# A change to a kernel

A Trainium2 kernel in Tile. Each change is traced through the code before it is run; then its result is given, and at the end why.

## The inputs

From the reference program:

~~~python
kernel_name = 'mk_gnn_preln_d1_gnn_r8_1a4c0d'
_drawn_inputs = setup_inputs
def setup_inputs(seed: int=0):
    np.random.seed(seed)
    _w = jnp.asarray
    def _rec_inputs():
        import jax
        import jax.numpy as jnp
        _gk = jax.random.key(seed)
        x = -0.0005121 + 1.001 * jax.random.normal(jax.random.fold_in(_gk, 1), (6250, 64), jnp.float32)
        _s = jax.random.randint(jax.random.fold_in(_gk, 2), (100000,), 0, 6250, jnp.int32)
        _d = jax.random.randint(jax.random.fold_in(_gk, 3), (100000,), 0, 6250, jnp.int32)
        _loop = jnp.arange(6250, dtype=jnp.int32)
        src = jnp.concatenate([_s, _d, _loop])
        dst = jnp.concatenate([_d, _s, _loop])
        _o = jnp.argsort(dst, stable=True)
        src = src[_o]
        dst = dst[_o]
        edge_attr_64 = -8.16379e-05 + 0.999858 * jax.random.normal(jax.random.fold_in(_gk, 12), (206250, 64), jnp.float32)
        return (x, src, dst, edge_attr_64)
    x, src, dst, edge_attr_64 = _rec_inputs()
    def _L0_gnn_setup():
        import jax, jax.numpy as jnp
        import numpy as np
        N_NODES = 6250
        N_EDGES = 200000
        HID = 64
        key = jax.random.key(seed)
        ks = jax.random.split(key, 8)
        node_feat = jax.random.normal(ks[0], (N_NODES, HID), dtype=jnp.float32)
        edge_feat = jax.random.normal(ks[1], (N_EDGES, HID), dtype=jnp.float32)
        src = jax.random.randint(ks[2], (N_EDGES,), 0, N_NODES, dtype=jnp.int32)
        dst = jax.random.randint(ks[3], (N_EDGES,), 0, N_NODES, dtype=jnp.int32)
        s1 = 1.0 / np.sqrt(HID)
        s2 = 1.0 / np.sqrt(2 * HID)
        W1 = jax.random.uniform(ks[4], (HID, 2 * HID), jnp.float32, -s1, s1)
        b1 = jax.random.uniform(ks[5], (2 * HID,), jnp.float32, -s1, s1)
        W2 = jax.random.uniform(ks[6], (2 * HID, HID), jnp.float32, -s2, s2)
        b2 = jax.random.uniform(ks[7], (HID,), jnp.float32, -s2, s2)
        return {'node_feat': node_feat, 'edge_feat': edge_feat, 'src': src, 'dst': dst, 'W1': W1, 'b1': b1, 'W2': W2, 'b2': b2}
    _L0_gnn_all = _L0_gnn_setup()
    _L0_gnn_in = {k: v for k, v in _L0_gnn_all.items() if k in ('W1', 'b1', 'W2', 'b2')}
    del _L0_gnn_all
    return {'x': x, 'src': src, 'dst': dst, 'edge_attr_64': edge_attr_64, 'L0_gnn_W1': _L0_gnn_in['W1'], 'L0_gnn_b1': _L0_gnn_in['b1'], 'L0_gnn_W2': _L0_gnn_in['W2'], 'L0_gnn_b2': _L0_gnn_in['b2']}
def setup_inputs(seed=0):
    import zlib
    import numpy as np
    out = dict(_drawn_inputs(seed))
    spreads = {}
    factors = {'L0_gnn_b1': 7.07, 'L0_gnn_b2': 3.761}
    for name, (base, spread) in spreads.items():
        noise = np.random.default_rng([zlib.crc32(name.encode()), seed]).standard_normal(out[name].shape)
        drawn = base * np.exp(spread * noise) if base else spread * noise
        out[name] = jnp.asarray(drawn.astype(out[name].dtype))
    for name, factor in factors.items():
        out[name] = (out[name] * factor).astype(out[name].dtype)
    return out
~~~

## The kernel

This version passes the check below. Parts that the changes do not touch are left out, as marked.

~~~python
import struct
from contextlib import ExitStack
import concourse.bass as bass
import concourse.tile as tile
from concourse import mybir
from concourse.bass import ds
from concourse.masks import make_identity
from concourse._compat import with_exitstack
F32 = mybir.dt.float32
BF16 = mybir.dt.bfloat16
I32 = mybir.dt.int32
I16 = mybir.dt.int16
U8 = mybir.dt.uint8
F8 = mybir.dt.float8e5
F32R = mybir.dt.float32r
AF = mybir.ActivationFunctionType
OP = mybir.AluOpType
AX = mybir.AxisListType
PSUM = bass.MemoryType.PSUM
P = 128
N = 6250
E = 206250
D = 64
HID = 128
EPS = 1e-5
NP = 126
J = 8
G = -(-E // (P * J))
GN = 256
GB = 2
W = 42
CN = 42
JQ = 4
JP = 3
CT = JQ * JP
CE = CT * P
CQ = JP * P
QS = (0, 9, 20, 24)
WQ = 18
QP = 32
assert WQ <= QP and JQ * QP == 128 and QS[-1] + WQ == CN
WR = 64
WR_BITS = 6
ACOLS = N + W + WR
GP = 20
GA = G - GP
EA = GA * P * J
JL = 4
assert (E - (G - 1) * P * J) <= P * JL and J % JL == 0
HI = 49
LO_BITS = 7
DST_BITS = 13
V = 3
SLOTS = 127
NX = 14
BT = 84
BN = V * BT
NW = 23
SB = 3
ST = 6
STEPS = BT // ST
FRESH = 8
SC = ST * V
TURNS = (13, 8, 3)
TURN = ((0, "k"), (1, "0"), (2, "1"), (2, "v"), (3, "p"))
SPLITS = (10, 15, 17)
CLEARS = (61, 47, 33, 19, 18)
# ... lines 68 to 83 stand in the diff
WPC = 64
TILES = (NW - 1) * BT + BTL
NWIN = TILES - NX
NS = NWIN * V
IC = -(-NWIN // P)
PC = -(-IC // 2)
FAR = 16383
NC = NS // CN
CV = CN // V
assert NC * CN == NS and BN % CN == 0 and CV * V == CN and NX == CV
RC = P // JQ
NT = -(-NC // RC)
L1 = 256
NR = GN * P * J // L1 // P
Q1 = 64
QA = Q1 + P
assert Q1 % 32 == 0 and Q1 + 96 <= GA < QA
DUMP = N + 2
A8 = 8
WS = 4
WL = 2
WE = 4
MARK = 0x4300
DIGIT_BITS = 0x4200
ONE = 0x3c
TOP = 0x60
HOTS = 3
ROWS = 3
EB = 36
HT = 18
R = 7 * EB
assert EB % HT == 0 and HT % ST == 0 and 32 * WS == P and 32 * WL >= HI and STEPS % 2 == 0 and FRESH % 2 == 0
HEAD_US = 1.7
STEP_US = 1.04
GATHER_US = 2.0
WORDS_US = 1.7
LAND_US = 4.0
NEED_P = N - 31 * GP - 6
OPENING_US = 8.0
def four_bytes(byte):
    return struct.unpack("<f", bytes([byte] * 4))[0]
@with_exitstack
def gnn_kernel(ctx: ExitStack, tc: tile.TileContext, x, src_t, dst_t, dst_g, edge, w1, b1, w2, b2, out):
    nc = tc.nc
    start = [b * BN - (NX * V if b > SB else 0) for b in range(NW)] + [NS]
    while start[-1] < N:
        start.append(min(start[-1] + BN, N))
    NB = len(start) - 1
    pairs = [(start[b + 1] - start[b]) // 2 for b in range(NB)]
    assert max(pairs) == NP and 2 * sum(pairs) == N
    def nodes(b):
        return start[b + 1] - start[b]
    def columns_of_block(b):
        return BN if b < NW - 1 else BTL * V
    def block_of(n):
        b = min(n // STEPS, NW - 1)
        return b, n - b * STEPS
    consts = ctx.enter_context(tc.tile_pool(name="consts", bufs=1))
    dram = ctx.enter_context(tc.tile_pool(name="dram", bufs=1, space=bass.MemoryType.DRAM))
    ps = ctx.enter_context(tc.tile_pool(name="ps", bufs=2, space=PSUM))
    work = ctx.enter_context(tc.tile_pool(name="work", bufs=2))
    small = ctx.enter_context(tc.tile_pool(name="small", bufs=1))
    table = dram.tile([HI * P, D], F32, name="table")
    packed = dram.tile([QA * P * J, 1], I32, name="packed")
    packed_1 = dram.tile([(Q1 + 1) * P * J, 1], I32, name="packed_1")
    agg = consts.tile([P, ACOLS], F32, name="sums")
    h2 = consts.tile([P, HI, 2 * D], F32R, name="h2")
    kq = consts.tile([P, 2, R, 2, 2], BF16, name="kq")
    kv = consts.tile([P, R, 2, 2], BF16, name="kv")
    hotb = consts.tile([P, HOTS, HT, (WS + WL) * A8], I32, name="hotb")
    late = ctx.enter_context(tc.tile_pool(name="late", bufs=1))
    pools = [tc.tile_pool(name=n, bufs=1, reuse_waits="tile") for n in ("lists", "other")]
    pr = pools[0].__enter__()
    order = tc.manual_schedule()
    order.__enter__()
    firsts_i = small.tile([P, NR], I32, name="firsts_i")
    nc.sync.dma_start(firsts_i.unsqueeze(2), dst_g.rearrange("q h (r k) -> q (h r) k", k=L1)[:, :, 0:1])
    src = pr.tile([P, GA * J], I32, name="src")
    dstn = pr.tile([P, 2, P * J], I32, name="dstn")
    dst_rows = dst_g.rearrange("q h k -> (q h) k")
# ... lines 164 to 179 left out
    starts = small.tile([1, NT * RC], F32, name="starts")
# ... lines 181 to 213 left out
    for k, of in enumerate((1.0 - W, 0.5, WQ - 0.5)):
        nc.gpsimd.memset(edge_w[:, k:k + 1], of)
    needed = small.tile([1, GP], F32, name="needed")
    nc.gpsimd.iota(needed, pattern=[[31, GP]], base=NEED_P, channel_multiplier=0,
                   allow_small_or_imprecise_dtypes=True)
# ... lines 219 to 275 left out
    pf = ps.tile([P, IC], F32, tag="po", name="pf", bufs=1)
# ... lines 277 to 302 left out
        at = rows_at + i * L1 if i < 11 else squares_at + (i - 11) * L1
# ... lines 304 to 314 left out
    rel = consts.tile([P, NT * RC, JQ, JP], BF16, name="rel")
# ... lines 316 to 320 left out
    cols = small.tile([P, NT + 1], F32, name="cols")
    cols_i = small.tile([P, NT], I32, name="cols_i")
# ... lines 323 to 330 left out
    def chunk_rows(c0, c1):
        px = known.pop(("s", c0))
# ... lines 333 to 342 left out
    def chunk_columns(t0, t1, tag="po", bufs=1):
        px = ps.tile([P, NT + 1], F32, tag=tag, name="pcols", bufs=bufs)
        quarters = known.pop(("q", t0))
        rows = [(t, quarters[:, (t - t0) * RC:(t - t0 + 1) * RC, :]) for t in range(t0, t1)]
        if t0 == 0:
            rows.append((NT, row_n))
        for t, of in rows:
            nc.tensor.matmul(px[:, t:t + 1], of.rearrange("o c q -> o (c q)"), ones[0:1, 0:1], start=True, stop=True)
        known["t", t0] = px
    def chunk_index(t0, t1):
        px = known.pop(("t", t0))
        nc.vector.tensor_copy(cols_i[:, t0:t1], px[:, t0:t1])
        nc.vector.tensor_scalar(cols[:, t0:t1], px[:, t0:t1], -float(CN), float(CN * EA), op0=OP.mult, op1=OP.add)
        if t0 == 0:
            nc.vector.tensor_copy(cols[:, NT:], px[:, NT:])
# ... lines 358 to 362 left out
    def chunk_nodes(t):
        dst = dsts.pop(t)
        relq = dst.bitcast(F32)
        nc.vector.tensor_scalar(relq, dst, cols[:, NT:], float(CN * RC * t), op0=OP.subtract, op1=OP.subtract)
        nc.vector.scalar_tensor_tensor(relq, iota_q, cols[:, t:t + 1], relq, op0=OP.subtract, op1=OP.max)
        known["n", t] = relq
    def chunk_turn(t):
        relq = known.pop(("n", t)).rearrange("r (p k) -> r k p", k=JP)
        pt = ps.tile([P, JP, P], F32, tag="po", name="pdst", bufs=1)
# ... lines 372 to 378 left out
    for b in range(NW):
# ... lines 380 to 383 left out
    of_block = [[u for u, unit in enumerate(units) if unit[0] == b] for b in range(NW)]
# ... lines 385 to 395 left out
            feats[u][k] = work.tile([P, CT, D], F32, name="feat", bufs=FEATS)
# ... lines 397 to 410 left out
    def chunk_sum(u, c):
        _, _, n, i = units[u]
        at = (i * GB + c) * D
        for k in range(JP):
            for q in range(JQ):
                j = q * JP + k
                nc.tensor.matmul(bank[q * QP:q * QP + WQ, at:at + D], hot_of[u][:, c, j, :], feats[u][c][:, j, :],
                                 start=(k == 0), stop=(k == JP - 1))
        for k in range(c, c + 1 if c < n - 1 else GB):
            load_chunk(u + FEATS // GB, k)
    def take_sums(b):
        n = sum(units[u][2] for u in of_block[b]) * D
# ... lines 423 to 434 left out
    def chunk_place(u):
# ... lines 436 to 446 left out
    def add_sums():
        for g, pa in to_add:
            done_at[g] = max(made)
            to = agg[:, ds(bases.pop(g), W)]
# ... lines 451 to 458 left out
    def sum_group(g, tiles):
        b = g % GB
        pa = bank[:, 512 - GB * W:].rearrange("p (b w) -> p b w", b=GB)[:, b, :]
        hot = hot_g.pop(g)
# ... lines 463 to 468 left out
        to_add.append((g, sum_p))
# ... lines 470 to 489 left out
    def norm_var(k):
        h0, h1 = thirds[k]
        nc.vector.tensor_reduce(var[:, h0:h1], squares.pop(k), AX.X, OP.add)
# ... lines 493 to 508 left out
        at = squares_at + 4 * L1 + h0 * D
# ... lines 510 to 513 left out
    def split_lower(k):
        h0, h1 = thirds[k]
        nc.vector.tensor_tensor(h2[:, h0:h1, D:], xh[:, h0:h1], uppers.pop(k), op=OP.subtract)
# ... lines 517 to 560 left out
        part, of = slice(e * P * JL // J, (e + 1) * P * JL // J), slice((G - 1) * J + e * JL, (G - 1) * J + (e + 1) * JL)
# ... lines 562 to 579 left out
    def unpack(i0, n, p, base, checked):
        words = words_of.pop(i0)[:p, :n]
# ... lines 582 to 620 left out
    def turn_values(i, p):
        code = unpacked.pop(i)
        pw = ps.tile([P, 512], F32, tag="po", name="pw", bufs=1)[:, :2 * P].rearrange("s (i k) -> s i k", k=2)
# ... lines 624 to 632 left out
    def key_copies(i, q, cols):
        pk = turned["k", i] if q == 0 else turned.pop(("k", i))
        for a, n, at in in_ring(cols):
# ... lines 636 to 639 left out
    def value_powers(i, cols):
        pw = turned.pop(("v", i))
        for a, n, at in in_ring(cols):
# ... lines 643 to 667 left out
        pn = ps.tile([P, IC], F32, tag="po", name="pnext", bufs=1)
# ... lines 669 to 671 left out
    def second_flags():
        ends, pn = flags["ends"], flags.pop("next")
# ... lines 674 to 678 left out
        prk = ps.tile([P, IC], F32, tag="po", name="prk", bufs=1)
# ... lines 680 to 684 left out
    def second_picks():
        flag, ends, prk = flags["flag"], flags["ends"], flags.pop("rank")
        fl = small.tile([P, 4, IC], F32, name="fl")
        rank = fl[:, 0, :]
        of = fl[:, 1:4, :].rearrange("p a i -> p i a")
# ... lines 690 to 698 left out
        pick, of = flags["pick"], flags["of"]
        px = ps.tile([P, 3], F32, tag="po", name="pxn", bufs=1)
# ... lines 701 to 703 left out
    def second_found():
        px = flags.pop("found")
# ... lines 706 to 711 left out
    def second_turn():
        pn = ps.tile([P, NX], F32, tag="po", name="psecond", bufs=1)
        nc.tensor.matmul(pn[:1, :], flags.pop("nodes"), ident[:NX, :NX], start=True, stop=True)
        flags["turned"] = pn
    def second_nodes():
        nc.vector.tensor_scalar(second_n, flags.pop("turned")[:1, :], float(DUMP), float(DUMP), op0=OP.add, op1=OP.min)
    def second_fetch():
        queue.insert(0, (WORDS_US / 2, lambda: fetch_words(2 * PC, 1, NX, [flags.pop("i")[:, :]])))
# ... lines 720 to 724 left out
        over = ps.tile([P, 512], F32, tag="po", name="over", bufs=1)[:, :GP * J]
# ... lines 726 to 731 left out
        over = ps.tile([P, 512], F32, tag="po", name="over", bufs=1)[:, :m]
# ... lines 733 to 740 left out
        pb = ps.tile([P, 3], F32, tag="po", name="pb", bufs=1)
# ... lines 742 to 744 left out
    def limits_found():
        pb = known.pop("b")
# ... lines 747 to 758 left out
        at = work.tile([P, EB, 2, A8], BF16, name="at", bufs=1)
        of = work.tile([P, EB, 2, WE], BF16, name="of", bufs=1)
# ... lines 761 to 773 left out
        at, of = codes[j * HT // EB]
# ... lines 775 to 782 left out
    def count(n):
# ... lines 784 to 791 left out
        of = pc.bitcast(U8).rearrange("p (m h k) -> p h m k", h=WPC, k=4)
        for u, v, c in ring_runs(b, s * SC, s * SC + m * V):
            to = ring[:, :, c:c + v - u].rearrange("p h (m k) -> p h m k", k=V)
            u, v = u // V - s * ST, v // V - s * ST
            ends = (0, FIRST, own) if b < NW - 1 and s == STEPS - 2 else (0, own)
            for h, z in zip(ends, ends[1:]):
# ... lines 798 to 806 left out
    after = consts.tile([P, HI * D], F32, tag="x", name="after")
    XB = 4
    spare = {}
    at = [0]
# ... lines 811 to 814 left out
    kept = [(b, min(b + XB, NW), b // XB % 2) for b in range(0, NW, XB)] + [(NW, NB, 2)]
    xs = [cut(n * 2 * D)[:NP].rearrange("p (b k d) -> p b k d", b=n, k=2) for n in (XB, XB, NB - NW)]
# ... lines 817 to 821 left out
    hids.append(spare["by_node"][:, :BN])
    hots_p = [cut(J * W) for _ in range(GB)]
    hids.append(hots_p[0][:, :BN])
    spare["hotp"] = [a.rearrange("p (j w) -> p j w", j=J) for a in hots_p]
    SECONDS = [(SB + 1) * STEPS + FRESH + 1 + 4 * k for k in range(-(-NX // 2))]
    def add_products(b):
        pv = pvs.pop(b)
# ... lines 829 to 847 left out
        b0, b1, slot = kept[g]
        assert all(b in stored for k in range(g) if kept[k][2] == slot for b in range(*kept[k][:2]))
# ... lines 850 to 860 left out
        b0, b1, slot = kept[g]
# ... lines 862 to 868 left out
    def mlp_hidden(b, k=0):
        n = start[b + 1] - start[b]
        made[b >= NW] = start[b + 1]
# ... lines 872 to 877 left out
        po = ps.tile([P, 2, D], F32, tag="pc" if k else "po", name="po", bufs=2 if k else 1)
# ... lines 879 to 881 left out
    def mlp_add(b):
        assert b in biased
        y = xs_of[b][:pairs[b]]
        nc.vector.tensor_tensor(y, outs.pop(b)[:pairs[b]], y, op=OP.add)
# ... lines 886 to 898 left out
    def fetch_h(g):
        if g not in parts_of:
            load_h(g)
        for j in range(tiles_of(g)):
            queue.append((GATHER_US, lambda j=j: gather(
                parts_of[g][:, j, :], table[:, :], src_p[:, (g - GA) * J + j:(g - GA) * J + j + 1], OP.add)))
        queue.append((0.0, lambda: fetched.setdefault(g, pool[0])))
    fetched = {}
    def pool_until(us):
        while queue and pool[0] <= us:
            cost, f = queue.pop(0)
            pool[0] += cost
            f()
    def features_h(g):
        read_bases(g, 1)
        sum_group(g, parts_of.pop(g))
        if g + ROWS < G:
            fetch_h(g + ROWS)
    fetch_pair(0)
    for i in range(4, 11):
        fetch_row(i)
    seek(2, 2)
    norm_var(0)
    for i in range(11, IC):
        fetch_row(i)
    src_turn(1)
    norm_var(1)
    firstp = small.tile([1, GP], F32, name="firstp")
    nc.vector.tensor_copy(firstp, firstp_i[:, GA % 2:])
    pe = ps.tile([P, GP], F32, tag="po", name="pe", bufs=1)
    nc.tensor.matmul(pe, ones[0:1, :], firstp, start=True, stop=True)
    seek(4, 2)
    set_by_scalar(fixed[:, :, :WS * A8], four_bytes(ONE))
    seek(6, 1)
    nc.scalar.activation(row2, pe, AF.Copy)
    src_copy(1)
    for f in unpack_pair(0):
        f()
    turn(0, P, columns(0))
    place(2, 5)
    chunk_starts(0, 2 * RC, "pc", 2)
    norm_mean(2)
    norm_center(2)
    src_merge(1)
    everything = packed.rearrange("(q k) o -> q (k o)", k=P * J)
    nc.sync.dma_start(everything[Q1:], dstn[:, 1])
    nc.sync.dma_start(everything[:Q1], dstn[:Q1, 0])
    for g in range(GA, GA + 2):
        load_h(g)
    encode(0)
    rows_of_tiles(0)
    pools[0].__exit__(None, None, None)
    ring = ctx.enter_context(pools[1]).tile([P, HI, (STEPS + FRESH) * SC], F32R, name="ring")
    norm_var(2)
    seek(7, 4)
    norm_root()
    chunk_rows(0, 2 * RC)
    chunk_quarters(0, 2)
    rows_of_tiles(1)
    chunk_columns(0, 2, "pc", 2)
    chunk_index(0, 2)
    fetch_dst(0)
    fetch_dst(1)
    fetch_pair(2)
    seek(11, 2)
    norm_scale()
    for k in range(3):
        norm_h(k)
    src_hi = late.tile([P, GP * J], I32, tag="part", name="src_hi")
    table_rows(src_p, src_hi)
    load(0)
    for g in range(GA + 2, GA + ROWS):
        load_h(g)
    load(1)
    load(2)
    before = {
        2: [lambda: [fetch_h(g) for g in range(GA, GA + ROWS)], lambda: seek(13, 2)],
        5: [lambda: chunk_nodes(0)],
        6: [lambda: chunk_turn(0), lambda: place(7, 8)],
        18: [find_groups],
        87: [lambda: chunk_starts(2 * RC, NC)],
        89: [lambda: chunk_rows(2 * RC, NC)],
        90: [lambda: chunk_quarters(2, NT)],
        93: [lambda: chunk_columns(2, NT)],
        95: [lambda: chunk_index(2, NT)],
        100: [lambda: outside(0), lambda: outside(1)],
        (NW - 1) * STEPS + 2: [limits],
        (NW - 1) * STEPS + 4: [limits_found],
    }
    for k, n in enumerate(CLEARS):
        before.setdefault(n, []).append(lambda k=k: clear(k, len(CLEARS)))
    for n in range(2 * RP):
        before.setdefault(106 + 14 * n, []).append(lambda n=n: inside_rel(n))
    for k in range(3):
        before.setdefault(SPLITS[k], []).append(lambda k=k: split_upper(k))
        before.setdefault(SPLITS[k] + 1, []).append(lambda k=k: split_lower(k))
    for n, f in zip(SECOND, (second_ends, second_flags, second_ranks, second_picks, second_words, second_found, second_fetch, second_turn, second_nodes)):
        before.setdefault(n, []).append(f)
    def deadline(c):
        return c // EB * EB // ST - EB // ST + AHEAD - 1
    turns = {}
    tops = {}
    def encoded(n):
        return ((n - AHEAD) * ST // EB + 2) * EB
    def unpack_later(n, f):
        fs = []
        before.setdefault(n, []).append(lambda: fs.extend(f()))
        for k in range(4):
            before.setdefault(n + k, []).append(lambda k=k: fs[k]())
    def turn_later(n, i, p, cols):
        for k, f in TURN:
            (turns if f in "kv" else tops).setdefault(n + k, []).append(
                {"k": lambda: turn_keys(i, p), "v": lambda: turn_values(i, p), "0": lambda: key_copies(i, 0, cols),
                 "1": lambda: key_copies(i, 1, cols), "p": lambda: value_powers(i, cols)}[f])
    for i in range(1, IC):
        c0, c1 = columns(i)[0][2], columns(i)[-1][2] + columns(i)[-1][1] - columns(i)[-1][0]
        n = min((n for n in range(deadline(c0) + 1 - TURN[-1][0]) if n % STEPS in (TURNS if i > 2 else (4 * i - 2,)) and c1 - R <= encoded(n)),
                key=lambda n: (i > 2 and TURNS.index(n % STEPS), -n))
        if i > 1 and i % 2 == 0:
            ahead = 9 if i > 2 else 4
            before.setdefault(max(n - 16 - ahead, 3), []).append(lambda i=i: i > 2 and queue.insert(
                0, (WORDS_US * 2, lambda: fetch_pair(i))))
            unpack_later(n - ahead, lambda i=i: unpack_pair(i))
        assert n <= (NW - 1) * STEPS + 7
        turn_later(n, i, P, columns(i))
    n = 27
    assert n + TURN[-1][0] <= deadline(SX)
    unpack_later(n - 4, lambda: unpack(2 * PC, 1, NX, second_b, NX))
    turn_later(n, 2 * PC, NX, [(0, NX, SX)])
    for t in range(1, NT):
        n = 78 + 14 * t
        before.setdefault(n, []).append(lambda t=t: t > 1 and queue.insert(0, (GATHER_US, lambda: fetch_dst(t))))
        n = 49 if t == 1 else 87 + 14 * t
        before.setdefault(n, []).append(lambda t=t: chunk_nodes(t))
        before.setdefault(n + 3, []).append(lambda t=t: chunk_turn(t))
    def clock(n):
        return n * HEAD_US if n < STEPS else STEPS * HEAD_US + (n - STEPS) * STEP_US
    for g in range(len(kept)):
        n = 40 + 4 * g if g < 2 else 94 if kept[g][2] == 2 else XB * g * STEPS + 10
        before.setdefault(n, []).append(lambda g=g: residual(g))
        before.setdefault(min(n + 12, NSTEP - 1), []).append(lambda g=g: add_b2(g))
# ... lines 1040 to 1045 stand in the diff
        for k, f in zip((0, late, late + 1, late + 2), (mlp_hidden, mlp_product, mlp_add, mlp_store)):
# ... lines 1047 to 1060 stand in the diff
        def f():
            add_sums()
            for m in range(NW + 1, NB):
                if (start[m + 1] + 30) * (E / N) <= upto * P * J and m not in queued:
                    queued.add(m)
                    ready.append(m)
        at_step(n, f)
    assert len(PART) == FRESH + 1
    for n in range(NSTEP):
        b, s = block_of(n)
        for f in tops.get(n, []) + before.get(n, []):
            f()
        if n % 2:
            count(n)
        if n % (HT // ST) == 0:
# ... lines 1076 to 1081 stand in the diff
            add_products(b - 1)
            if b - 1 > SB:
                ready.append(b - 1)
        if n in SECONDS:
            k = SECONDS.index(n)
            add_seconds(2 * k)
            if 2 * k + 2 >= NX:
                ready[:0] = range(SB + 1)
        if s in LAYERS and ready:
            mlp(ready.pop(0), n, LAYERS[s])
        for f in later.pop(n, []) + turns.pop(n, []):
            f()
        if n >= 3:
            if s in (GROUPS if b < NW - 1 else LAST_GROUPS) and h_next < G and fetched.get(h_next, 1e9) + LAND_US <= clock(n + 2):
                group_hot(h_next)
                at_step(n + 2, features_h, h_next)
                h_next += 1
                add_later(n + 5)
            if n == 3:
                pool[0] = clock(n - 1) + OPENING_US
            pool_until(clock(n) + LAND_US)
    pool_until(2 * NSTEP * STEP_US)
    for n in sorted(later):
        for f in later[n]:
            f()
    add_sums()
    b = NW - 1
    take_sums(b)
    ends = [m for m in range(NW + 1, NB) if m not in queued and
            (start[m + 1] + 30) * (E / N) <= h_next * P * J] + ready
    queued.update(ends)
    ends = sorted(ends + [m for m in range(NW, NB) if m not in queued])
    queued.update(ends)
    rest = range(h_next, G)
    for g in rest[:GB]:
        group_hot(g)
    def last_group(g):
        add_sums()
        if g >= h_next + GB:
            group_hot(g)
        features_h(g)
    early = len([m for m in ends if m < NW])
    assert all(m < NW for m in ends[:early])
    placed = [(lambda: [chunk_place(u) for u in of_block[b]], 0)]
    pieces = []
    for m in ends[:early]:
        pieces += [(lambda m=m: mlp_hidden(m, 0), 4)] + placed + [
            (lambda m=m: mlp_product(m, 0), 2), (lambda m=m: [mlp_add(m), mlp_store(m)], 0)]
        placed = []
    pieces += placed + [(lambda g=g: last_group(g), 3) for g in rest] + [(add_sums, 3)]
    for k, m in enumerate(ends[early:], 1):
        pieces += [(lambda k=k, m=m: mlp_hidden(m, k % 3), 8), (lambda k=k, m=m: mlp_product(m, k % 3), 0),
                   (lambda m=m: [mlp_add(m), mlp_store(m)], 0)]
    whole, done, past = max(HI, sum(n for _, n in pieces)), 0, 0
    for f, n in pieces:
        f()
        past += n
        products(b, done, HI * past // whole)
        done = HI * past // whole
    products(b, done, HI)
    add_products(b)
    k = (len(ends) - early + 1) % 3
    mlp_hidden(b, k)
    mlp_product(b, k)
    mlp_add(b)
    mlp_store(b)
    for g in range(GA, G):
        assert done_at[g] <= 31 * (g - GA) + NEED_P, (g, done_at[g], 31 * (g - GA) + NEED_P)
    order.__exit__(None, None, None)
    odd = nc.values_load(odd_i, min_val=0, max_val=4)
    with tc.If(odd > 0):
        nc.vector.memset(agg, 0.0)
        firsts_of = hotb[:, 0].rearrange("p i w -> p (i w)")[:, :G].bitcast(F32)
        bases_of = hotb[0:1, 1].rearrange("p i w -> p (i w)")[:, :G]
        top = small.tile([P, 2, 2], F32, name="top")
        dst4 = [work.tile([P, P * J // 2], I32, tag="feat", bufs=FEATS, name="dst4") for _ in range(4)]
        for k in range(4):
            nc.sync.dma_start(dst4[k], dst_g[:, k // 2, k % 2 * (P * J // 2):(k % 2 + 1) * (P * J // 2)])
        wides = [work.tile([1, G], dt, tag="hotf", name="wides") for dt in (F32, I32)]
        for which in (OP.min, OP.max):
# ... lines 1162 to 1167 left out
            pe2 = ps.tile([P, GN], F32, tag="po", name="pe2", bufs=1)
# ... lines 1169 to 1199 left out
                pr2 = ps.tile([D, WR], F32, tag="po", name="pr2", bufs=1)
# ... lines 1201 to 1212 left out
def kernel(x, src, dst, edge_attr_64, L0_gnn_W1, L0_gnn_b1, L0_gnn_W2, L0_gnn_b2):
# ... lines 1214 to 1237 left out
    args = [nc.dram_tensor(f"in_{k}", a.shape, mybir.dt.from_np(a.dtype), kind="ExternalInput").ap()
            for k, a in arrays.items()]
    args.append(nc.dram_tensor("out_y", (N, D), F32, kind="ExternalOutput").ap())
# ... lines 1241 to 1244 left out
~~~

## The check

Each version is built for the chip and then run in the instruction-level simulator with its race detector on. The run must end, and the outputs must be finite and agree with the reference within bounds. A version can fail by a data race, a semaphore race, a deadlock, NaN or inf, wrong values, a read of memory that it has not written, or a refusal by the build. The simulator fills memory that was never written with NaN and refuses most reads of bytes that still belong to an earlier tile. Tile gives a tile its slot at its first write; tiles of one tag take their slots in the order in which the code first writes them, while other ready work may be reordered; a deadlock over slots is found when the kernel is built.

## Change 1, to the kernel above

~~~diff
--- before.py
+++ after.py
@@ -68,16 +68,17 @@
 SECOND = (7, 8, 9, 10, 11, 13, 14, 20, 22)
 FIRST = 12
 PART = (0, 0, 12, 12, 24, 24, 36, 36, HI)
-CHUNKS = ((9, 9), (11, 11), (13, 13))
+EARLY_CHUNKS = ((9, 9), (11, 11), (13, 13))
+CHUNKS = ((7, 9), (9, 11), (13, 15))
 FEATS = 6
 FIRST_CHUNKS = ((9, 9), (11, 11), (15, 15))
 LAST_CHUNKS = ((5, 5), (9, 9))
-HOT_AT = (3, 6, 10)
-TAKE = (4, 0)
-PLACE = (6, 3)
-GROUPS = (1, 3)
+HOT_AT = (3, 5, 10)
+TAKE = (4, 0, 2)
+PLACE = (6, 3, 5)
+GROUPS = (1, 7)
 LAST_GROUPS = (1, 5)
-LAYERS = {11: 2, 5: 2}
+LAYERS = {11: 2, 7: 2}
 BY_VECTOR = 24
 BTL = 56
 PAIR = 2 * ST
@@ -1040,6 +1041,7 @@
     ready = []
     queued = set()
     later = {}
+    soon = {}
     def at_step(step, f, *a):
         later.setdefault(step, []).append(lambda: f(*a))
     def mlp(m, n, late):
@@ -1047,14 +1049,18 @@
             at_step(n + k, f, m)
     for b in range(NW):
         n = b * STEPS
-        for u, at_c, at_h in zip(of_block[b], FIRST_CHUNKS if b == 0 else CHUNKS if b < NW - 1 else LAST_CHUNKS, HOT_AT):
+        for u, at_c, at_h in zip(of_block[b], FIRST_CHUNKS if b == 0 else EARLY_CHUNKS if b == 1 else CHUNKS if b < NW - 1 else LAST_CHUNKS, HOT_AT):
             at_step(n + (at_c[0] - 2 if b == 0 else at_h), chunk_hot, u)
             for c in range(units[u][2]):
-                at_step(n + at_c[c], chunk_sum, u, c)
+                k = at_c[c]
+                when = later
+                if 1 < b < NW - 1:
+                    when = soon if k in (7, STEPS + 1) else turns if (k, c) == (9, 0) else later
+                when.setdefault(n + k, []).append(lambda u=u, c=c: chunk_sum(u, c))
         if b < NW - 1:
-            at_step(n + STEPS + TAKE[b > 0], take_sums, b)
+            at_step(n + STEPS + TAKE[min(b, 2)], take_sums, b)
             for u in of_block[b]:
-                at_step(n + STEPS + PLACE[b > 0], chunk_place, u)
+                at_step(n + STEPS + PLACE[min(b, 2)], chunk_place, u)
     h_next = GA
     def add_later(n):
         upto = h_next
@@ -1076,6 +1082,8 @@
             rows_of_tiles(n // (HT // ST) + 1)
         if n % (EB // ST) == AHEAD and n // (EB // ST) * EB + EB < TILES:
             encode(n // (EB // ST) + 1)
+        for f in soon.pop(n, []):
+            f()
         if b and 1 <= s < FRESH:
             products(b - 1, PART[s], PART[s + 1])
         if b and s == FRESH:
~~~

### Trace

1. The diff, hunk by hunk.
 - Constants: `EARLY_CHUNKS` takes the old chunk times and `CHUNKS` becomes `((7, 9), (9, 11), (13, 15))`. `HOT_AT`, `TAKE` and `PLACE` change, `GROUPS` goes to (1, 7), and `LAYERS` goes from `{11: 2, 5: 2}` to `{11: 2, 7: 2}`. These move work that uses `bank`, the hot tiles, the `feat` tag and the PSUM tag "po".
 - A new dict `soon`.
 - The block loop puts `chunk_sum` calls into `soon`, `turns` or `later`, and indexes `TAKE` and `PLACE` by `min(b, 2)`.
 - The step loop pops `soon` before `products`.

2. Numbers. STEPS = 84/6 = 14, FRESH = 8, BN = 252, NW = 23, SB = 3, NX = 14. TILES = 22·84 + 56 = 1904, NWIN = 1890, NS = 5670, NC = 135, RC = 32, NT = 5. A full block has 252/42 = 6 chunks, so three units of two.

3. Does `chunk_sum` still run in unit and chunk order, the order in which it calls `load_chunk(u + FEATS // GB, k)` for the six `feat` slots? Take a middle block, b = 2 (n = 28). u0 c0 is at 35 in `soon`, u0 c1 at 37 in `later`, u1 c0 at 37 in `turns`, u1 c1 at 39, u2 c0 at 41, and u2 c1 at 43 in `soon`. The line `later.pop(n, []) + turns.pop(n, [])` puts u0 c1 before u1 c0, so the order holds. Block 1 uses 23, 25 and 27, all before 35. Block 21 ends at 294 + 15 = 309 and block 22 starts at 313. The feature order is kept.

4. Is `bank` overwritten or read too early? Block 2's last sum is in `soon` at 43 and `take_sums(2)` is in `later` at 42 + 2 = 44. Block 3's first sum is at 49. Block 0 takes at 18, after 15; block 1 takes at 28, after 27. Block 21 takes at 308 + 2 = 310, after 309 and before 313. Each start/stop group over k = 0..2 lies inside one call in its own quadrant, so the zero region that a start clears (the Trainium skill, PSUM page: bank × quadrants) holds no other group still open. The bank timing stands.

5. Hot tiles. In a middle block they are made at 3, 5 and 10. Unit 0 is done at 9, before the hot at 10. The next block's hots at 17 and 19 come after unit 1 (11) and unit 2 (15). Block 22 makes its second hot at 5, in `later` after unit 0's sums at 5. Even two slots suffice. The rows of `rel` for t = 1 are turned at 52 and first needed in block 5, at 73 or later. Nothing is read before it exists.

6. `GROUPS` = (1, 7): `group_hot` runs at s = 1 or 7, `features_h` two steps later, `add_sums` at n + 5, so 6 and 12. Each group is added before the group two later reuses its `g % GB` columns. The body of `sum_group` is partly left out; nothing printed contradicts this.

7. `LAYERS` = {11, 7}. `mlp(m, n, 2)` queues hidden at n, product at n + 2, add at n + 3, store at n + 4. The product's tile is `tag="pc" if k else "po"` with `bufs=... 1` for k = 0, and `at_step(n + k, f, m)` passes no k, so it sits in the single "po" slot. It holds that slot from its first write at n + 2 until `mlp_add` at n + 3. For s = 7 that is s = 9 to 10, where it used to be 7 to 8. Which other "po" tiles stay live across steps in 9 to 10?
 - `turn_values` allocates at s = 1, 10 or 5, in `turns`, and `value_powers` reads at the next step's `tops`. At s = 10 the allocation follows `mlp_add`, which is in `later`. No overlap.
 - `chunk_columns(2, NT)` is `before[93]` with default `tag="po", bufs=1`. It keeps its tile in `known["t", t0]`, and `chunk_index(2, NT)` reads it at `before[95]`. Step 93 is 84 + 9, so s = 9 of block 6. This one needs a check.

8. Does an MLP start at n = 91 (b = 6, s = 7)? `ready` first gets block 4 at n = 78 (b = 5, s = 8, `b - 1 > SB`), which s = 11, n = 81, pops. `SECONDS` is 65 + 4k for k = 0..6, so 65 to 89. At n = 89, k = 6 and 2·6 + 2 = 14 >= NX, so `ready[:0] = range(SB + 1)` puts in 0, 1, 2, 3. At n = 91, s = 7 is in `LAYERS` and `ready` is not empty, so `mlp(0, 91, 2)` runs on every build: hidden at 91, product at 93, add at 94.

9. Steps 93 to 95, in written order:
 - 93, `before`: `chunk_columns(2, 5)` writes `pcols` into the only "po" slot with PE matmuls.
 - 93, `later`: `mlp_product(0)` first writes its own "po" tile. It needs the slot, which `pcols` holds until its last reader.
 - 94, `later`: `mlp_add(0)`, `nc.vector.tensor_tensor(y, outs.pop(b)..., y)`, reads the product.
 - 95, `before`: `chunk_index(2, 5)`, `nc.vector.tensor_copy(cols_i[:, t0:t1], px[:, t0:t1])`, is the reader that would free `pcols`.
 The product waits for `chunk_index`, `chunk_index` stands behind `mlp_add` on the VectorE queue, and `mlp_add` waits for the product. The code lies inside `tc.manual_schedule()`, whose name and use say the written order is kept. The Trainium skill's TensorE page calls VectorE strict FIFO, so the add cannot be overtaken on the chip either. This is a cycle.

10. Could the old code hold the same cycle? With s = 5, the MLP began at n = 89, its product was at 91 and its add at 92. `pcols` was written at 93 and read at 95. The s = 11 MLP starts at 95, with its product at 97. There was no overlap, so the new 7 creates it. The diff does not move the entries at 93 and 95.

11. Is the slot perhaps different? The early call passes `"pc", 2`, but the one at 93 passes only (2, NT), so the defaults apply. The pool's `bufs=2` is overridden by `bufs=1` in both tiles. The cycle stays.

12. Weighing. The moved sums, hots and takes hold by their step order. The MLP moved to s = 7 meets `chunk_columns` at step 93 in a one-slot PSUM tag, on every schedule that keeps the written order. Slot deadlocks are found at build, before any value is computed. The forecast is a deadlock over the "po" slot between `mlp_product(0)`, `mlp_add(0)` and `chunk_index(2, NT)`.

Verdict before the run: it deadlocks (chance of passing: 6 in 100).

### Result

The version deadlocked.

~~~text
DeadlockException: Deadlock detected!
Tile po_2815 (needed by I-2816, InstMatmult from kernel.py::881) is waiting for a slot of tag 'po' (without tag= or offset=, a tile's tag is its name) of pool 'ps' (bufs=1); all of that tag's slots are held by pcols_2781.
Tile feat_2835 (needed by I-2836, InstDMACopy from kernel.py::398) is waiting for a slot of tag 'feat' (without tag= or offset=, a tile's tag is its name) of pool 'work' (bufs=6); all of that tag's slots are held by feat_2456, feat_2503, feat_2543, feat_2580, feat_2753, feat_2813.
If the tiles on a line above must be live at the same time, raise bufs= for their tag or give some of them another tag.
  line 1249, in kernel: with tile.TileContext(nc) as tc:
~~~

## Trying a fix

Step 9 names this cycle: po_2815 is the tile of mlp_product(0) at step 93, pcols_2781 is held from chunk_columns(2, NT) to chunk_index(2, NT) at step 95. The index must stand before the product; directly after the columns, it keeps the MLP at s = 7.

~~~diff
--- before.py
+++ after.py
@@ -981,6 +981,5 @@
         89: [lambda: chunk_rows(2 * RC, NC)],
         90: [lambda: chunk_quarters(2, NT)],
-        93: [lambda: chunk_columns(2, NT)],
-        95: [lambda: chunk_index(2, NT)],
+        93: [lambda: chunk_columns(2, NT), lambda: chunk_index(2, NT)],
         100: [lambda: outside(0), lambda: outside(1)],
         (NW - 1) * STEPS + 2: [limits],
~~~

Both VectorE readers of pcols now stand in `before` of step 93, ahead of mlp_product(0) in `later`, so the slot is released without waiting on mlp_add(0). The hold only shrinks and no tile is added; columns 2 to NT of cols_i and cols are first used later. The feat line should vanish with the stalled queues. What remains is a second overlap or value fault in left-out lines, which weighs less than the closed cycle. Chance of passing: 83 in 100.

The patched version passed the check.

The run confirms that the cycle is gone and that no second fault stood behind it; the patched version was not run on a chip. The patch cures the fault, keeps all of the change and gives up only the steps between columns and index. "The index must stand before the product" is too strong: both at 95, after `mlp_add(0)`, would also part the holds. "columns 2 to NT" holds only with `NT` left out, as in the slice `t0:t1`: column `NT` of `cols` is written by `chunk_index(0, 2)` and read from step 5.

## Why change 1 failed

A one-slot tag under a fixed written order lets no second tile's first write stand between a tile's first write and its last read, if that last read stands behind work that needs the second tile. The rule comes from the code (`bufs=1`, `tc.manual_schedule()`) and the message; the Trainium skill's TensorE page adds that VectorE is strict FIFO.

In the first kernel, s = 5 protected these entries: product 91, add 92, `pcols` 93 to 95.

On a chip. The build stops while the instructions are being ordered, so no program exists and nothing reaches a chip.

The trace in hindsight. The forecast was right. Steps 8 and 9 decided it, and the run of the patched version bears them out.

Step 7 is false in "`turn_values` allocates at s = 1, 10 or 5": `(4 * i - 2,)` gives s = 4 and 8 for i = 1 and 2. Those fall in early blocks, before the first MLP at step 81.

Step 9 is false where the `tensor_copy` "is the reader that would free `pcols`": the last reader is the following `tensor_scalar` into `cols`.

Steps 5 and 6 rested partly on left-out bodies (`chunk_hot`, `sum_group`). The result settles step 11's doubt: the slot is one, `bufs=1`. The `feat` line of the message was a consequence of the same cycle: the patched version passed with the slots of `feat` unchanged.

To carry over. When work is moved to other steps under a fixed written order, list, for each one-slot tag, the steps from first write to last read of every tile and look for another tile's first write inside, counting the order of the lists within a step. Where there is one, check that the last read does not stand behind work that needs that other tile.
